# A change to a kernel

A Trainium2 kernel in raw Bass. Each change is traced through the code before it is run; then its result is given, and at the end why.

## The inputs

The reference program's inputs, by name, type and shape:

~~~text
L0_attn_x: float32 [4, 1024, 128]
L0_attn_qkv_w: float32 [384, 128]
L0_attn_temperature: float32 [16, 1, 1]
L0_attn_proj_w: float32 [128, 128]
L0_attn_proj_b: float32 [128]
L0_ffn_weight_q: int8 [128, 128]
L0_ffn_weight_scale: float32 [128]
L0_ffn_bias: float32 [128]
L1_attn_Wq: float32 [128, 128]
L1_attn_Wk: float32 [128, 128]
L1_attn_Wv: float32 [128, 128]
L1_attn_q_gamma: float32 [8]
L1_attn_q_beta: float32 [8]
L1_attn_k_gamma: float32 [8]
L1_attn_k_beta: float32 [8]
L1_attn_Wo: float32 [128, 128]
L1_attn_bo: float32 [128]
L1_ffn_w_gate: int32 [384, 128]
L1_ffn_w_up: int32 [384, 128]
L1_ffn_w_down: int32 [128, 384]
~~~

## The kernel

This version passes the check below. Parts that the changes do not touch are left out, as marked.

~~~python
from contextlib import ExitStack
import numpy as np
import concourse.bass as bass
from concourse import mybir
ALU = mybir.AluOpType
ACT = mybir.ActivationFunctionType
AX = mybir.AxisListType
F32 = mybir.dt.float32
F32R = mybir.dt.float32r
BF16 = mybir.dt.bfloat16
I32 = mybir.dt.int32
I8 = mybir.dt.int8
P = 128
B, S, C = 4, 1024, 128
H, D = 16, 8
GH = 4
GB = H // GH
HR = P // GH
SR = HR // 2
HALF = 512
NH2 = S // HALF
KT = S // P
TC = HALF // P
NCH = B * S // HALF
HID = 384
NJ = HID // P
PARTS = 2
PRODUCTS = PARTS * PARTS
SLOTS = 3
PS = 6
KB = 3
VB = 4
BK = HALF // 32
ACC, SIDE = 6, 7
LN_EPS = 1e-5
# ... lines 36 to 41 stand in the diff
PASSES = [(layer, c // NH2, c % NH2, g) for layer, c in CHUNKS for g in range(GB)]
NP = len(PASSES)
def keys_of(layer, qh):
    return HALF * (qh + 1) if layer else S
def pass_steps(layer, qh):
# ... lines 47 to 54 left out
STEPS = []
# ... lines 56 to 62 left out
NS = len(STEPS)
# ... lines 64 to 101 left out
FIRST_KEYS = [("prep", 1, "pe", "qkT", 1), ("prep", 1, "dve", "scale_q", 0), ("prep", 1, "dve", "temp", 0),
              ("prep", 1, "pe", "qkT", 0)]
def side_order():
# ... lines 105 to 110 left out
        after = first_slot(passes_of(0, c // NH2 * NH2 - NH2 - 1)[-1]) + 3 if c >= 2 * NH2 else 0
        jobs.append(dict(name="prep", c=c, after=after, due=first_slot(passes_of(0, c // NH2 * NH2)[0]) - 4))
    for c in range(NCH):
        after = LAST_STEP[passes_of(0, c)[-1]] + 4
        jobs.append(dict(name="mid", c=c, after=after, due=min(first_slot(passes_of(1, c)[0]) - 4, after + 28)))
    for c in range(NCH - 1):
        after = LAST_STEP[passes_of(1, c)[-1]] + 4
# ... lines 118 to 120 left out
        j.update(n=0, ready=0.0)
# ... lines 122 to 127 left out
    for s in range(2, NS + 1):
# ... lines 129 to 136 left out
        done = False
        late = []
        for p in range(1, NP, 2):
# ... lines 140 to 147 left out
            if g == GB - 1 and LAST_STEP[p] + 3 == s:
                out[s].append((None, p, "pe", "proj", p))
                dve, lag, done = max(dve, at[s + 1] + 1.0) + 0.7, lag + 1.0, True
        for j in live:
# ... lines 152 to 167 left out
            done = True
# ... lines 169 to 203 left out
    for name, c, e, what, k in [x for items in SIDE_ORDER for x in items] + END_ORDER:
# ... lines 205 to 215 left out
def check_order():
    for p, (layer, b, qh, g) in enumerate(PASSES):
        job = ("prep", "mid")[layer]
# ... lines 219 to 221 left out
        for c in range((b + 2) * NH2, min((b + 3) * NH2, NCH)):
            assert slot_of(job, c, "qkv", TC - 1) > max(FIRST[p - VB + 1], 0) + 3 if p >= VB else True, (p, c)
    outs = [slot_of("last", c, "ln_out_y", 1) for c in range(NCH)]
# ... lines 225 to 227 left out
class Chain:
    def __init__(self, eng, sem):
        self.eng, self.sem, self.n = eng, sem, 0
    def step(self, ins):
        self.n += 1
        ins.then_inc(self.sem, 1)
        return self.n
    def need(self):
        self.eng.wait_ge(self.sem, self.n)
    def link(self, ins):
        self.step(ins)
        self.need()
def bc(ap, shape):
    return ap.to_broadcast(shape)
def rsqrt_begin(v, ch, y, x, t):
    ch.link(v.tensor_scalar(t.bitcast(I32), x.bitcast(I32), 1, None, ALU.logical_shift_right))
    ch.link(v.tensor_scalar(y.bitcast(I32), t.bitcast(I32), -1.0, float(RSQRT_SEED), ALU.mult, ALU.add))
def rsqrt_newton(v, ch, y, x, t):
# ... lines 246 to 255 stand in the diff
    parts_dram = nc.dram_tensor("parts_scratch", (2, 2, B, GB * P, S), F32, kind="Internal").ap()
    shift_dram = nc.dram_tensor("shift_scratch", (GH * PARTS, HALF), F32, kind="Internal").ap()
    x_all = sb("x_all", [P, NCH, TC, C], F32)
    v_all = sb("v_all", [P, 2, 2, KT, C], F32)
    w_qkv = sb("w_qkv", [P, 2, 3 * C], F32)
    w_out = sb("w_out", [P, 2, C], F32)
    w_ffn8 = sb("w_ffn8", [P, C // 4], I32)
    w_ffn = sb("w_ffn", [P, C], BF16)
    w_hid_i = sb("w_hid_i", [P, 3, HID], I32)
# ... lines 265 to 272 stand in the diff
    ident = sb("ident", [P, P], F32)
    ident_b = sb("ident_b", [P, P], BF16)
    q_st = sb("q_st", [P, KB, HALF], F32R)
    k_st = sb("k_st", [P, KB, S], F32R)
    v_st = sb("v_st", [P, VB, KT, GH, HR], F32)
# ... lines 278 to 283 left out
    far_any = sb("far_any", [P, 1], I32)
    future = sb("future", [P, P], F32)
    row_max = sb("row_max", [P, GH, TC], F32)
    shift_parts = sb("shift_parts", [P, 4, GH, PARTS, TC], F32R)
    shiftT = sb("shiftT", [GH * PARTS * TC, P], F32)
# ... lines 289 to 292 left out
    warm = sb("warm", [P, HALF], BF16)
    squares = sb("squares", [P, C], F32)
    job = {}
    for name in ("prep", "mid"):
        job[name] = {
            "qkv": sb(f"{name}_qkv", [P, TC, 3 * C], F32), "sq": sb(f"{name}_sq", [P, TC, 2 * C], F32),
            "qk": sb(f"{name}_qk", [P, TC, 2 * C], F32), "st": sb(f"{name}_st", [P, 3, TC * 32], F32),
            "part": sb(f"{name}_part", [P, 2, PARTS, HALF], F32R),
        }
    tok = {}
    for name in ("mid", "last"):
        tok[name] = {
            "st": sb(f"{name}_tok", [P, 7, 2 * TC], F32), "bn": sb(f"{name}_bn", [P, TC, 6], F32),
            "y1": sb(f"{name}_y1", [P, TC, C], F32), "y2": sb(f"{name}_y2", [P, TC, C], F32),
        }
    yT = sb("yT", [P, HALF], F32)
    yTp = sb("yTp", [P, PARTS, HALF], F32R)
    cst = sb("cst", [P, 3, 2 * H], F32)
    yo = sb("yo", [P, TC, C], F32)
    xq = sb("xq", [P, TC, C], BF16)
    xqT = sb("xqT", [P, HALF], BF16)
    hT = sb("hT", [P, NJ, HALF], F32)
# ... lines 315 to 325 stand in the diff
    v_in, more_v_in = sem("v_in"), sem("more_v_in")
    scores_ready = sem("scores_ready")
    probs_ready = sem("probs_ready")
    masked = sem("masked")
    sums_ready = sem("sums_ready")
    sums_turned = sem("sums_turned")
    side_filled, side_read = sem("side_filled"), sem("side_read")
    x_in = [sem(f"x_in{n}") for n in range(2)]
    warm_ready, head_qkv, norms_ready = sem("warm_ready"), sem("head_qkv"), sem("norms_ready")
    head_turned, end_filled, h_ready, end_down = sem("head_turned"), sem("end_filled"), sem("h_ready"), sem("end_down")
    named = lambda what: {n: sem(f"{n}_{what}") for n in job}
    qkv_copied = named("qkv_copied")
    v_stored = named("v_stored")
    qk_ready = named("qk_ready")
    parts_ready = named("parts_ready")
    parts_out = named("parts_out")
    own = {n: sem(f"{n}_own") for n in ("prep", "mid", "last", "turn")}
    xq_ready = sem("xq_ready")
    attn_ready, norm_ready = sem("attn_ready"), {n: sem(f"{n}_norm") for n in tok}
    tanh_ready, out_ready, y_out = sem("tanh_ready"), sem("out_ready"), sem("y_out")
    row_scores, row_read, shift_made = sem("row_scores"), sem("row_read"), sem("shift_made")
    shiftT_ps, shift_copied, shift_own = sem("shiftT_ps"), sem("shift_copied"), sem("shift_own")
# ... lines 348 to 361 stand in the diff
        def load_x(c):
            if c >= 2:
                sp.wait_ge(qkv_copied["prep"], c - 1)
            sp.dma_start(xT[:, c % 2, :], a["xT"][:, c * HALF:(c + 1) * HALF]).then_inc(x_in[c % 2], 16)
        def rows(p, u, dst, cols, done):
            layer, b, qh, g = PASSES[p]
            sp.dma_start(dst.bitcast(F32), parts_dram[layer, u, b, g * P:(g + 1) * P, cols]).then_inc(done, 16)
        def load_rows(p):
            layer, b, qh, g = PASSES[p]
            sp.wait_ge(parts_out[layer_job[layer]], 16 * NOUT * chunks_needed(layer, b, qh))
            if p >= KB:
                sp.wait_ge(scores_ready, 2 * FIRST[p - KB + 1])
            keys = keys_of(layer, qh)
            rows(p, 1, k_st[:, p % KB, 0:keys], slice(0, keys), rows_in[p % KB])
            rows(p, 0, q_st[:, p % KB, :], slice(qh * HALF, (qh + 1) * HALF), rows_in[p % KB])
        def store_parts(name, c, u):
            sp.wait_ge(parts_ready[name], c * 2 + (2 - u))
            view = parts_dram[layer_job.index(name), u, c // NH2].rearrange("(r y) s -> r y s", y=PRODUCTS)
            for p in range(PARTS):
                y = slice(p, PRODUCTS, PARTS) if u else slice(p * PARTS, (p + 1) * PARTS)
                sp.dma_start(view[:, y, (c % NH2) * HALF:(c % NH2 + 1) * HALF],
                             bc(buffers(name, c)["part"][:, u, p, :].bitcast(F32).unsqueeze(1), [P, PARTS, HALF])
                             ).then_inc(parts_out[name], 16)
# ... lines 385 to 391 stand in the diff
                         (w_out[:, 0, :], a["w0_proj"]), (w_out[:, 1, :], a["w1_out"]),
                         (w_ffn8[:], a["w0_ffn"]), (w_hid_i[:, 0, :], a["w_gate"]),
# ... lines 394 to 426 stand in the diff
            sp.wait_ge(shift_out, p * 16 + 16)
            for h in range(GH):
                sp.dma_start(shift_st[h * HR:h * HR + PARTS, :].bitcast(F32),
                             shift_dram[h * PARTS:(h + 1) * PARTS, :]).then_inc(shift_in, 16)
        todo = [(first_slot(p), 0, "shifts", p, None) for p in range(NP)]
        for p in range(1, NP):
# ... lines 433 to 438 stand in the diff
            for c in range(2 if name == "prep" else 0, NCH):
                for u in (1, 0):
                    todo.append((slot_of(name, c, "qkT", u) + 1, 1, name, c, u))
        for c in range(NCH):
            todo.append((slot_of("last", c, "ln_out_y", 1) + (1 if c < NCH - 2 else 0.0005), 4, "out", c, None))
        todo.sort(key=lambda x: x[:2])
        def steps(shifted):
            for _, _, what, n, u in todo:
                if what == "shifts":
                    if shifted:
# ... lines 449 to 454 stand in the diff
                    store_out(n)
                else:
                    store_parts(what, n, u)
        with sp.If(far_scores > 0):
            steps(True)
        with sp.Else():
            steps(False)
        sp.wait_ge(y_out, 16 * NCH)
        for name in job:
            sp.wait_ge(parts_out[name], 16 * NOUT * NCH)
    @block.gpsimd
    def _(pool):
        g_ = nc.gpsimd
        g_.memset(ident[:], 0.0).then_inc(pool_consts, 1)
        pool.wait_ge(pool_consts, 1)
        g_.affine_select(out=ident[:], in_=ident[:], compare_op=ALU.not_equal, fill=1.0, base=0,
# ... lines 471 to 473 left out
        g_.memset(v_st[:, 0, :, :, D:D + 1], 1.0).then_inc(pool_consts, 1)
        def store_v(name, c):
            pool.wait_ge(qkv_copied[name], c + 1)
            g_.tensor_copy(v_all[:, layer_job.index(name), c // NH2 % 2, tiles_of(c), :],
                           buffers(name, c)["qkv"][:, :, 2 * C:3 * C]).then_inc(v_stored[name], 1)
        def copy_v(p, t):
            layer, b, qh, g = PASSES[p]
            return g_.tensor_copy(v_st[:, p % VB, t, :, p % 2 * SR:p % 2 * SR + D], v_all[:, layer, b % 2, t, g * GH * D:(g + 1) * GH * D]
                                  .rearrange("p t (h d) -> p t h d", d=D))
        def load_v(p):
# ... lines 484 to 486 left out
            pool.wait_ge(v_stored[layer_job[layer]], chunks_needed(layer, b, qh))
            copy_v(p, slice(0, keys_of(layer, qh) // P)).then_inc(v_in, 1)
        def mask(s):
            for pr in range(2):
                k = 2 * s + pr
                pool.wait_ge(probs_ready, k + 1)
# ... lines 493 to 500 stand in the diff
        pool.wait_ge(v_stored["prep"], 2)
        copy_v(0, slice(TC, KT)).then_inc(more_v_in, 1)
        g_.memset(v_st[:, 1:VB], 0.0).then_inc(pool_consts, 1)
        g_.memset(future[:], 0.0).then_inc(pool_consts, 1)
        pool.wait_ge(pool_consts, 6)
        g_.memset(v_st[:, 1:VB:2, :, :, SR + D:SR + D + 1], 1.0).then_inc(pool_consts, 1)
        g_.memset(v_st[:, 2, :, :, D:D + 1], 1.0).then_inc(pool_consts, 1)
        g_.affine_select(out=future[:], in_=future[:], compare_op=ALU.is_ge, fill=-1e38, base=0,
                         pattern=[[-1, P]], channel_multiplier=1).then_inc(pool_consts, 1)
        g_.tensor_copy(ident_b[:], ident[:]).then_inc(pool_consts, 1)
# ... lines 511 to 513 left out
        todo = [(s + 1, 0, "mask", s) for s in range(NS) if STEPS[s][4]]
        for p in range(1, NP):
            layer, b, qh, g = PASSES[p]
            got = [slot_of(layer_job[layer], c, "qkv", TC - 1) for c in range(chunks_needed(layer, b, qh))]
            todo.append((max([FIRST[p - VB + 1] + 2 if p >= VB else 0] + [s + 1 for s in got]), 2, "load", p))
        for name in job:
            for c in range(2 if name == "prep" else 0, NCH):
                todo.append((slot_of(name, c, "qkv", TC - 1) + 1, 1, name, c))
        todo.sort(key=lambda x: x[:2])
        for _, _, what, n in todo:
# ... lines 524 to 527 left out
            else:
                store_v(what, n)
    @block.scalar
    def _(act):
        def tanh(c, j):
# ... lines 533 to 562 stand in the diff
            for pr in range(2):
                k = 2 * s + pr
                if pr == 0 and s >= PS // 2:
                    act.wait_ge(sums_ready, s - PS // 2 + 1)
                act.wait_ge(scores_ready, k + 1)
# ... lines 568 to 575 left out
        for name, c, e, what, j in END_ORDER:
            if what == "gate":
                tanh(c, j)
        for j in range(NJ):
            act.wait_ge(end_filled, 2 * j + 1)
            nc.scalar.activation(th_of(j), ps[:, 2 * j, :], ACT.Tanh, scale=0.5 / 127).then_inc(tanh_ready, 1)
    @block.tensor
    def _(pe):
        mm, tp = nc.tensor.matmul, nc.tensor.transpose
        def turn4(src, dst, idn):
            for t in range(TC):
                last_ = tp(dst[:, t * P:(t + 1) * P], src(t), idn[:])
            return last_
        def gates():
            pe.wait_ge(side_read, FILL["last", NCH - 1, "normT", 0] + 1)
# ... lines 591 to 604 left out
        def stage(name, c, what, k):
            if what == "gates":
                return gates()
            if what == "downs":
                return downs()
            fill = FILL[name, c, what, k]
            if fill:
                pe.wait_ge(side_read, fill)
            if what == "proj":
                layer, b, qh, g = PASSES[k]
                if k == GB - 1:
                    pe.wait_ge(late_consts, 1)
                pe.wait_ge(attn_ready, k // GB + 1)
                for t in range(TC):
                    last_ = mm(side[:, t * P:(t + 1) * P], attn[:, t * P:(t + 1) * P], w_out[:, layer, :],
                               start=True, stop=True)
            elif what == "normT":
                pe.wait_ge(norm_ready[lane(name, c)], norm_number(name, c))
                last_ = turn4(lambda t: x_all[:, c, t, :] if name == "mid" else tok[lane(name, c)]["y1"][:, t, :], side, ident)
            elif what == "xqT":
                pe.wait_ge(xq_ready, c + 1)
                last_ = turn4(lambda t: xq[:, t, :], side_b, ident_b)
            elif what == "ffn":
                for t in range(TC):
                    last_ = mm(side[:, t * P:(t + 1) * P], xqT[:, t * P:(t + 1) * P], w_ffn[:], start=True, stop=True)
            elif what == "qkv":
                src = xT[:, c % 2] if name == "prep" else yT
                if name == "prep" and k == 0:
                    pe.wait_ge(x_in[c % 2], c // 2 * 16 + 16)
                last_ = mm(side[:, 0:3 * C], src[:, k * P:(k + 1) * P], w_qkv[:, 0 if name == "prep" else 1, :],
                           start=True, stop=True)
            elif what == "qkT":
                pe.wait_ge(qk_ready[name], 2 * c + 2 - k)
                last_ = turn4(lambda t: buffers(name, c)["qk"][:, t, k * C:(k + 1) * C], side, ident)
            elif what in ("gate", "up"):
                for n in range(PARTS):
                    last_ = mm(side, w_hid[:, 0 if what == "gate" else 1, k * P:(k + 1) * P], yTp[:, n, :],
                               start=(n == 0), stop=(n == PARTS - 1))
            elif what == "down":
                for j in range(NJ):
                    last_ = mm(side[:, k * P:(k + 1) * P], hT[:, j, k * P:(k + 1) * P],
                               w_down[:, j * P:(j + 1) * P], start=(j == 0), stop=(j == NJ - 1))
            last_.then_inc(side_filled, 1)
        def scores(k, shifted):
            p, kt, lo, w, m, first, last = STEPS[k // 2]
            if k % 2 == 0 and first:
                pe.wait_ge(rows_in[p % KB], 32 * (p // KB + 1) + (32 * PRODUCTS - 32 if p % KB == 0 else 0))
                if shifted:
                    shifts(p)
            if k % 2 == 0 and p == 0 and kt == TC:
                pe.wait_ge(more_rows_in, 16 * PRODUCTS)
# ... lines 656 to 666 left out
        def sums(s):
# ... lines 668 to 678 left out
            for h in range(GH):
                last_ = mm(acc[HR * h:HR * (h + 1), lo:HALF], v_st[:, p % VB, kt, h, :],
# ... lines 681 to 683 left out
        def shifts(p):
# ... lines 685 to 688 left out
            if p == 0:
                pe.wait_ge(more_rows_in, 16 * PRODUCTS)
                pe.wait_ge(pool_consts, POOL_CONSTS + 1)
            for r in range(NR):
# ... lines 693 to 697 left out
                for kh in range(-(-keys // HALF)):
                    w = min(HALF, keys - kh * HALF)
                    last_ = mm(ps[:, 2 * (r % 2) + kh, 0:w], q_st[row, p % KB, t * P:(t + 1) * P],
                               k_st[row, p % KB, kh * HALF:kh * HALF + w], start=True, stop=True)
                last_.then_inc(row_scores, 1)
# ... lines 703 to 711 stand in the diff
            for t in range(TC):
# ... lines 713 to 725 stand in the diff
                    if e == "pe":
                        stage(name, c, what, k)
# ... lines 728 to 733 stand in the diff
                        scores(k, shifted)
                pending = s > 1 and STEPS[s - 1][5] and STEPS[s - 1][0] % 2 == 0
# ... lines 736 to 752 stand in the diff
        tt, ts, stt = v.tensor_tensor, v.tensor_scalar, v.scalar_tensor_tensor
        chain = {n: Chain(dve, own[n]) for n in own}
        cc = Chain(dve, sem("consts_own"))
# ... lines 756 to 765 stand in the diff
            m, t = cst[:, 0, :], cst[:, 1, :]
            ch.link(v.tensor_reduce(m[:, 0:1], tfac[:].rearrange("p h d -> p (h d)"), AX.X, ALU.max,
                                    apply_absolute_value=True))
            ch.link(ts(far[:, 0:1], m[:, 0:1], BOUND, None, ALU.is_gt))
            ch.link(v.tensor_reduce(m[:, 2:4], gb[:, 0, :, :], AX.X, ALU.max, apply_absolute_value=True))
            ch.link(tt(t[:, 0:2 * D], gb[:, 1, :, :].rearrange("p u d -> p (u d)"),
# ... lines 772 to 781 stand in the diff
        def later_consts(what, k):
            ch = cc
            full, half = [P, KT, 2, D], [P, KT, 2, D // 2]
            by_pos = lambda n, j: gb[:, n, :, j].unsqueeze(1)
            turned_beta = job["mid"]["sq"][:, 0, 0:KT * 2 * D].rearrange("p (t u d) -> p t u d", t=KT, u=2)
            if what == "weights":
                dve.wait_ge(late_in, 16 * NLATE)
# ... lines 789 to 791 left out
            elif what == "centre":
                heads = w_qkv[:, 1, 0:2 * C].rearrange("p (h d) -> p h d", d=D)
                mean = cst[:, 2, :]
                ch.link(v.tensor_reduce(mean, heads, AX.X, ALU.add))
                ch.link(ts(mean, mean, 1.0 / D, None, ALU.mult))
                ch.step(tt(heads, heads, bc(mean.unsqueeze(2), [P, 2 * H, D]), ALU.subtract))
            elif k == 0:
                cos = bc(rope[:, :, 0:1, :], full)
                ch.step(tt(rot[:, 0], cos, bc(by_pos(0, slice(0, D)), full), ALU.mult))
                ch.step(tt(rot[:, 2], cos, bc(by_pos(1, slice(0, D)), full), ALU.mult))
            else:
# ... lines 803 to 809 left out
                dve.sem_inc(late_consts, 1)
        side_t = side.rearrange("p (t c) -> p t c", t=TC)
        def layernorm(name, what, src, dst):
            ch, s_, bn = chain[name], tok[name]["st"], tok[name]["bn"]
            if what == "ln_stats":
                for t in range(TC):
                    ch.step(v.bn_stats(bn[:, t, :], src[:, t, :]))
                ch.need()
            elif what == "ln_aggr":
# ... lines 819 to 822 left out
                ch.link(ts(s_[:, 1, 0:TC], mv[:, :, 1], LN_EPS, None, ALU.add))
            elif what == "ln_rs1":
                rsqrt_begin(v, ch, s_[:, 2, 0:TC], s_[:, 1, 0:TC], s_[:, 3, 0:TC])
                rsqrt_newton(v, ch, s_[:, 2, 0:TC], s_[:, 1, 0:TC], s_[:, 3, 0:TC])
            elif what == "ln_rs2":
                for _ in range(2):
                    rsqrt_newton(v, ch, s_[:, 2, 0:TC], s_[:, 1, 0:TC], s_[:, 3, 0:TC])
            else:
                for t in range(TC):
                    ch.step(ts(dst[:, t, :], src[:, t, :], s_[:, 0, 2 * t:2 * t + 1], s_[:, 2, t:t + 1],
                               ALU.subtract, ALU.mult))
                ch.need()
# ... lines 835 to 840 stand in the diff
                per = lambda k: s_[:, k, 0:n].rearrange("p (t u) -> p t u", u=2)
                wide = [P, TC, 2, C]
            else:
                by = lambda x: x.rearrange("p t (h d) -> p t h d", d=D)
                per = lambda k: s_[:, k, 0:n].rearrange("p (t h) -> p t h", t=TC)
                wide = [P, TC, 2 * H, D]
            by_u = lambda x: x.rearrange("p t (u h d) -> p t u h d", u=2, d=D)
            table = lambda k, d: bc(rot[:, k, tiles_of(c), :, d].unsqueeze(3), [P, TC, 2, H, d.stop - d.start])
            if what == "square":
                ch.link(tt(sq[:], qk, qk, ALU.mult))
            elif what == "norms":
                ch.link(v.tensor_reduce(per(0), by(sq[:]), AX.X, ALU.add))
            elif what == "rs1":
                if name == "prep":
                    ch.link(ts(s_[:, 0, 0:n], s_[:, 0, 0:n], 1e-24, None, ALU.max))
                else:
                    ch.link(ts(s_[:, 0, 0:n], s_[:, 0, 0:n], 1.0 / D, LN_EPS, ALU.mult, ALU.add))
                rsqrt_begin(v, ch, s_[:, 1, 0:n], s_[:, 0, 0:n], s_[:, 2, 0:n])
                rsqrt_newton(v, ch, s_[:, 1, 0:n], s_[:, 0, 0:n], s_[:, 2, 0:n])
            elif what == "rs2":
                for _ in range(2):
                    rsqrt_newton(v, ch, s_[:, 1, 0:n], s_[:, 0, 0:n], s_[:, 2, 0:n])
            elif what == "scale":
                ch.link(tt(by(out[:] if name == "prep" else qk), by(qk), bc(per(1).unsqueeze(3), wide), ALU.mult))
                if name == "prep":
                    dve.sem_inc(qk_ready[name], 1)
            elif what in ("scale_q", "scale_k"):
# ... lines 868 to 870 left out
                if u:
                    dve.sem_inc(qk_ready[name], 1)
            elif what == "temp":
                ch.link(tt(out[:, :, 0:C], out[:, :, 0:C],
                           bc(tfac[:].rearrange("p h d -> p (h d)").unsqueeze(1), [P, TC, C]), ALU.mult))
                dve.sem_inc(qk_ready[name], 1)
            elif what == "rope0":
                ch.link(tt(by_u(sq[:]), by_u(qk), table(0, slice(0, D)), ALU.mult))
            elif what == "rope1":
                for k in range(2):
                    d = slice(k * (D // 2), (k + 1) * (D // 2))
                    ch.step(tt(by_u(out[:])[:, :, :, :, d], by_u(qk)[:, :, :, :, 1 - k::2], table(1, d), ALU.mult))
                ch.need()
            elif what == "rope2":
                ch.link(tt(out[:], out[:], sq[:], ALU.add))
            else:
                ch.link(tt(by_u(out[:]), by_u(out[:]), table(2, slice(0, D)), ALU.add))
                dve.sem_inc(qk_ready[name], 2)
        def whole_chunk(what, p):
            layer, b, qh, g = PASSES[p]
            c, ch = b * NH2 + qh, chain["turn"]
            if what == "turn":
# ... lines 893 to 896 left out
                ch.link(v.reciprocal(rd[:], got_[:, :, :, D]))
                ch.link(tt(heads_t[:].rearrange("p (k g d) -> p k g d", g=GB, d=D)[:, :, g - 1:g + 1, :], got_[:, :, :, 0:D],
                           bc(rd[:].unsqueeze(3), [P, BK, 2, D]), ALU.mult))
            elif what == "yT":
                v.transpose(attn[:], heads_t[:]).then_inc(attn_ready, 1)
# ... lines 902 to 907 stand in the diff
            if name == "consts":
                later_consts(what, k)
            elif what in ("square", "norms", "rs1", "rs2", "scale", "scale_q", "scale_k", "temp", "rope0", "rope1", "rope2", "rope3"):
                rows_norm(name, c, what)
            elif name is None:
                whole_chunk(what, k)
            else:
                ln = lane(name, c)
                ch, y1, y2, s_ = chain[ln], tok[ln]["y1"], tok[ln]["y2"], tok[ln]["st"]
                if what == "ln_out":
                    layernorm(ln, what, x_all[:, c], y1)
                    if name == "last":
                        dve.sem_inc(norm_ready[ln], 1)
                elif what == "ln_out_x":
                    layernorm(ln, what, y2, x_all[:, c])
                    dve.sem_inc(norm_ready[ln], 1)
                elif what == "ln_out_y":
# ... lines 925 to 927 left out
                    dve.sem_inc(out_ready, 1)
# ... lines 929 to 939 left out
                elif what == "round":
                    ch.link(ts(y2[:], y2[:], -128.0, MAGIC, ALU.max, ALU.add))
                    ch.link(ts(xq[:], y2[:], -MAGIC, None, ALU.add))
                    dve.sem_inc(xq_ready, 1)
# ... lines 944 to 947 left out
        def end_gates():
            for j in range(NJ):
                dve.wait_ge(tanh_ready, NJ * (NCH - 1) + j + 1)
                chain["last"].link(stt(out=th_of(j), in0=th_of(j), scalar=1.0, in1=ps[:, 2 * j, :], op0=ALU.add, op1=ALU.mult))
                dve.wait_ge(end_filled, 2 * j + 2)
                stt(out=hT[:, j, :], in0=ps[:, 2 * j + 1, :], scalar=0.5 / 127 ** 3, in1=th_of(j), op0=ALU.mult,
                    op1=ALU.mult).then_inc(h_ready, 1)
# ... lines 955 to 961 left out
        def read(name, c, what, k):
# ... lines 963 to 969 left out
            if what == "proj":
                layer, b, qh, g = PASSES[k]
                x = x_all[:, b * NH2 + qh, :, :]
                tt(x, side_t, x, ALU.add).then_inc(side_read, 1)
                got()
            elif what == "normT" and name == "last":
                ch = chain[lane(name, c)]
                ch.link(v.tensor_copy(yTp[:, 0, :], side))
                tt(yTp[:, 1, :], side, yTp[:, 0, :].bitcast(F32), ALU.subtract).then_inc(side_read, 1)
# ... lines 979 to 990 left out
            elif what == "qkv":
                if k == 0 and c:
                    dve.wait_ge(v_stored[name], c)
                if k == 0 and (name, c) == ("mid", 0):
                    dve.wait_ge(v_stored["prep"], 2)
                v.tensor_copy(job[name]["qkv"][:, k, :], side[:, 0:3 * C]).then_inc(side_read, 1)
                if k == TC - 1:
                    got()
                    dve.sem_inc(qkv_copied[name], 1)
            elif what == "qkT":
                part, ch = buffers(name, c)["part"], chain[name]
                if k == 1 and c and (name, c) != ("prep", 1):
                    dve.wait_ge(parts_out[name], c * (16 * NOUT))
                if k == 1 and (name, c) == ("mid", 0):
                    dve.wait_ge(parts_out["prep"], 2 * (16 * NOUT))
                    dve.wait_ge(more_rows_in, 16 * PRODUCTS)
                if k == 1 and (name, c) == ("prep", 2):
                    dve.wait_ge(rows_in[0], 32 * PRODUCTS)
                ch.link(v.tensor_copy(part[:, k, 0, :], side))
                tt(part[:, k, 1, :], side, part[:, k, 0, :].bitcast(F32), ALU.subtract).then_inc(side_read, 1)
                got()
                dve.sem_inc(parts_ready[name], 1)
            elif what == "gate":
                dve.wait_ge(tanh_ready, c * NJ + (k + 1))
                stt(out=th[:], in0=th[:], scalar=1.0, in1=side, op0=ALU.add,
                    op1=ALU.mult).then_inc(side_read, 1)
                got()
            elif what == "up":
                stt(out=hT[:, k, :], in0=side, scalar=0.5 / 127 ** 3, in1=th[:], op0=ALU.mult,
                    op1=ALU.mult).then_inc(side_read, 1)
            elif what == "down":
                b = tok[lane(name, c)]
                tt(b["y2"][:, k, :], side_t[:, k, :], b["y1"][:, k, :], ALU.add).then_inc(side_read, 1)
                if k == TC - 1:
                    got()
        def shifts(p):
# ... lines 1027 to 1030 left out
            for r in range(NR):
# ... lines 1032 to 1034 left out
                row = ps[:, 2 * (r % 2):2 * (r % 2) + 2, :].rearrange("p a s -> p (a s)")
                if layer:
                    ch.link(tt(row[:, keys - P:keys], row[:, keys - P:keys], future[:], ALU.add))
# ... lines 1038 to 1042 left out
            tt(shift_parts[:, 0, :, 1, :], m, shift_parts[:, 0, :, 0, :].bitcast(F32),
               ALU.subtract).then_inc(shift_made, 1)
            dve.wait_ge(shiftT_ps, p + 1)
            ch.link(v.tensor_copy(shiftT[:], ps[0:GH * PARTS * TC, 4, 0:P]))
            dve.sem_inc(shift_copied, 1)
        def units(items):
            for name, c, e, what, k in items:
                read(name, c, what, k) if e == "pe" else piece(name, c, what, k)
        first_consts()
        flags()
        for c in range(2):
# ... lines 1054 to 1060 stand in the diff
                rows_norm("prep", c, "temp")
# ... lines 1062 to 1069 stand in the diff
            if shifted:
                units(FIRST_KEYS)
            for s in range(NS + 1):
                if shifted:
                    for p in range(NP):
                        if first_slot(p) == s:
                            shifts(p)
                units([x for x in SIDE_ORDER[s] if not (shifted and x in FIRST_KEYS)])
            units(END_ORDER)
        counted = {n: ch.n for n, ch in chain.items()}
        counted_consts = cc.n
        with dve.If(far_scores > 0):
            steps(True)
        for n, ch in chain.items():
            ch.n = counted[n]
        cc.n = counted_consts
        with dve.Else():
            steps(False)
def rope_table():
    pos = np.arange(S, dtype=np.float32)[:, None]
    di = np.arange(0, D, 2, dtype=np.float32) / np.float32(D)
    theta = pos * np.exp(-di * np.float32(np.log(10000.0)), dtype=np.float32)
    cos = np.repeat(np.cos(theta), 2, axis=1)
    sin = np.repeat(np.sin(theta), 2, axis=1)
    sin[:, :D // 2] *= -1
    return np.ascontiguousarray(np.concatenate([cos, sin], axis=1), dtype=np.float32)
def rows_by_pass(w):
    return w.reshape(GB, GH, D, C).transpose(1, 0, 2, 3).reshape(P, C)
def kernel(**inputs):
    import concourse.bacc as bacc
    from concourse.bass_utils import run_bass_kernel_spmd as run
    g = {k: np.asarray(v) for k, v in inputs.items()}
    x = g["L0_attn_x"].reshape(B * S, C)
    arrays = {
        "x": x, "xT": x.T,
        "w0_qkv": g["L0_attn_qkv_w"].T, "w0_proj": rows_by_pass(g["L0_attn_proj_w"].T), "w0_ffn": g["L0_ffn_weight_q"].T,
# ... lines 1106 to 1116 stand in the diff
    arrays["w0_ffn"] = arrays["w0_ffn"].view(np.int32)
    nc = bacc.Bacc("TRN2", target_bir_lowering=False, num_devices=1)
    a = {k: nc.dram_tensor("in_" + k, v.shape, mybir.dt.from_np(v.dtype), kind="ExternalInput").ap() for k, v in arrays.items()}
    a["out"] = nc.dram_tensor("out", (B * S, C), F32, kind="ExternalOutput").ap()
    with ExitStack() as ctx:
        program(nc, a, ctx)
    got = run(nc, [{"in_" + k: v for k, v in arrays.items()}], core_ids=[0])
    return got.results[0]["out"].reshape(B, S, C)
~~~

## The check

Each version is built for the chip and then run in the instruction-level simulator with its race detector on. The run must end, and the outputs must be finite and agree with the reference within bounds. A version can fail by a data race, a semaphore race, a deadlock, NaN or inf, wrong values, a read of memory that it has not written, or a refusal by the build. The simulator fills memory that was never written with NaN and refuses most reads of bytes that still belong to an earlier tile.

## Change 1, to the kernel above

~~~diff
--- before.py
+++ after.py
@@ -36,6 +36,7 @@
 MAGIC = float(3 << 22)
 RSQRT_SEED = 0x5F3759DF
 BOUND = 60.0
+MARGIN = 1.01
 NR = GH * TC
 CHUNKS = [(0, 0), (0, 1), (0, 2), (0, 3), (1, 0), (0, 4), (1, 1), (0, 5),
           (1, 2), (0, 6), (1, 3), (0, 7), (1, 4), (1, 5), (1, 6), (1, 7)]
@@ -246,10 +247,6 @@
     ch.link(v.scalar_tensor_tensor(out=t, in0=y, scalar=-0.5, in1=y, op0=ALU.mult, op1=ALU.mult))
     ch.link(v.tensor_tensor(t, t, x, ALU.mult))
     ch.link(v.scalar_tensor_tensor(out=y, in0=t, scalar=1.5, in1=y, op0=ALU.add, op1=ALU.mult))
-def rsqrt(v, ch, y, x, t):
-    rsqrt_begin(v, ch, y, x, t)
-    for _ in range(3):
-        rsqrt_newton(v, ch, y, x, t)
 def program(nc, a, ctx):
     sb = lambda n, s, d: ctx.enter_context(nc.sbuf_tensor(n, s, d))
     sem = lambda n: ctx.enter_context(nc.semaphore(n))
@@ -265,8 +262,9 @@
     w_hid = sb("w_hid", [P, 2, HID], F32R)
     w_down = sb("w_down", [P, HID], F32)
     vecs = sb("vecs", [P, 4, C], F32)
-    temp = sb("temp", [P, H], F32)
-    gb = sb("gb", [P, 2, 2, D], F32)
+    small = sb("small", [P, H + 4 * D], F32)
+    temp = small[:, 0:H]
+    gb = small[:, H:H + 4 * D].rearrange("p (n u d) -> p n u d", n=2, u=2)
     rope = sb("rope", [P, KT, 2, D], F32)
     rot = sb("rot", [P, 3, KT, 2, D], F32)
     tfac = sb("tfac", [P, H, D], F32)
@@ -315,11 +313,13 @@
     th = sb("th", [P, HALF], F32)
     ps = ctx.enter_context(nc.psum_tensor("ps", [P, 8, HALF], F32))
     acc, side = ps[:, ACC, :], ps[:, SIDE, :]
+    head_bank = {1: ps[:, TC, :], 0: ps[:, TC + 1, :]}
     side_b = side.bitcast(BF16)[:, 0:HALF]
     def slot(k):
         q = k % SLOTS
         return ps[:, 2 * q:2 * q + 2, :]
     w_in, small_in, late_in = sem("w_in"), sem("small_in"), sem("late_in")
+    x_first_in, x_rest_in, head_copied = sem("x_first_in"), sem("x_rest_in"), sem("head_copied")
     pool_consts, flags_made, late_consts = sem("pool_consts"), sem("flags_made"), sem("late_consts")
     rows_in = [sem(f"rows_in{n}") for n in range(KB)]
     more_rows_in = sem("more_rows_in")
@@ -348,14 +348,17 @@
     shift_out, shift_in = sem("shift_out"), sem("shift_in")
     NOUT = 2 * PARTS
     POOL_CONSTS = 11
-    WARM = 10
-    NLATE = 12 + NCH
+    WARM = (10, 7, 2, 15)
+    NLATE = 9
     layer_job = ("prep", "mid")
     buffers = lambda name, c: job["mid" if (name, c) == ("prep", 1) else name]
     th_of = lambda j: th[:] if j == 0 else th_end[j - 1]
     tiles_of = lambda c: slice((c % NH2) * TC, (c % NH2 + 1) * TC)
     def chunks_needed(layer, b, qh):
         return b * NH2 + (NH2 if layer == 0 else qh + 1)
+    def first_rows(eng, u, dst, y):
+        part = job["prep"]["part"][0:P // PRODUCTS, u, y % PARTS if u else y // PARTS, :]
+        eng.dma_start(dst[y:P:PRODUCTS, 0, 0:HALF].bitcast(F32), part.bitcast(F32)).then_inc(rows_in[0], 16)
     block = ctx.enter_context(nc.Block())
     @block.sync
     def _(sp):
@@ -385,7 +388,6 @@
         def store_out(c):
             sp.wait_ge(out_ready, c + 1)
             sp.dma_start(a["out"][c * HALF:(c + 1) * HALF, :].rearrange("(t p) c -> p t c", p=P), yo[:]).then_inc(y_out, 16)
-        sp.dma_start(w_qkv[:, 0, :], a["w0_qkv"]).then_inc(w_in, 16)
         load_x(0)
         load_x(1)
         for dst, src in ((w_qkv[:, 1, :], a["w1_qkv"]),
@@ -394,33 +396,24 @@
                          (w_hid_i[:, 1, :], a["w_up"]),
                          (w_hid_i[:, 2, :].rearrange("p (j c) -> p j c", j=NJ),
                           a["w_down"].rearrange("(j p) c -> p j c", p=P)),
-                         (vecs[:, 0, :], a["b_proj"].partition_broadcast(P)),
-                         (vecs[:, 1, :], a["s_ffn"].partition_broadcast(P)),
-                         (vecs[:, 2, :], a["b_ffn"].partition_broadcast(P)),
-                         (vecs[:, 3, :], a["b_out"].partition_broadcast(P)),
+                         (vecs[:].rearrange("p n c -> p (n c)"), a["vecs"].partition_broadcast(P)),
                          (rope[:].rearrange("p t a d -> p t (a d)"), a["rope"].rearrange("(t p) a -> p t a", p=P))):
             sp.dma_start(dst, src).then_inc(late_in, 16)
         load_x(2)
-        sp.wait_ge(parts_ready["prep"], 1)
-        for y in range(PRODUCTS):
-            sp.dma_start(k_st[y:P:PRODUCTS, 0, 0:HALF].bitcast(F32),
-                         job["prep"]["part"][0:P // PRODUCTS, 1, y % PARTS, :].bitcast(F32)).then_inc(rows_in[0], 16)
+        for u, dst in ((1, k_st), (0, q_st)):
+            sp.wait_ge(parts_ready["prep"], 2 - u)
+            for y in range(PRODUCTS // 2):
+                first_rows(sp, u, dst, y)
         store_parts("prep", 0, 1)
         store_parts("prep", 0, 0)
+        sp.wait_ge(flags_made, 1)
+        far_scores = sp.value_load(far_any[0:1, 0:1], min_val=0, max_val=1)
         sp.wait_ge(parts_ready["prep"], 3)
         for y in range(PRODUCTS):
             sp.dma_start(k_st[y:P:PRODUCTS, 0, HALF:S].bitcast(F32),
                          job["mid"]["part"][0:P // PRODUCTS, 1, y % PARTS, :].bitcast(F32)).then_inc(more_rows_in, 16)
         store_parts("prep", 1, 1)
-        for c in range(2):
-            sp.dma_start(x_all[:, c, :, :], a["x"][c * HALF:(c + 1) * HALF, :]
-                         .rearrange("(t p) c -> p t c", p=P)).then_inc(late_in, 16)
         store_parts("prep", 1, 0)
-        for c in range(2, NCH):
-            sp.dma_start(x_all[:, c, :, :], a["x"][c * HALF:(c + 1) * HALF, :]
-                         .rearrange("(t p) c -> p t c", p=P)).then_inc(late_in, 16)
-        sp.wait_ge(flags_made, 1)
-        far_scores = sp.value_load(far_any[0:1, 0:1], min_val=0, max_val=1)
         def shift_rows(p):
             sp.wait_ge(shift_copied, p + 1)
             sp.dma_start(shift_dram.rearrange("r (t q) -> (r t) q", q=P), shiftT[:]).then_inc(shift_out, 16)
@@ -433,6 +426,7 @@
             layer, b, qh, g = PASSES[p]
             parts = [slot_of(layer_job[layer], c, "qkT", 0) for c in range(chunks_needed(layer, b, qh))]
             todo.append((max([first_slot(p - KB + 1) + 2 if p >= KB else 1] + [s + 1 for s in parts]), 3, "rows", p, None))
+        todo += [(10 + 2 * c, 5, "x_all", c, None) for c in range(NCH)]
         for c in range(3, NCH):
             todo.append((slot_of("prep", c - 1, "qkv", TC - 1) + 1, 2, "x", c, None))
         for name in job:
@@ -449,6 +443,9 @@
                         shift_rows(n)
                 elif what == "rows":
                     load_rows(n)
+                elif what == "x_all":
+                    sp.dma_start(x_all[:, n, :, :], a["x"][n * HALF:(n + 1) * HALF, :]
+                                 .rearrange("(t p) c -> p t c", p=P)).then_inc(x_rest_in if n else x_first_in, 16)
                 elif what == "x":
                     load_x(n)
                 elif what == "out":
@@ -493,8 +490,8 @@
                 block_ = probs[:, k % PS, :, 0:P]
                 g_.affine_select(out=block_, in_=block_, compare_op=ALU.is_ge, fill=0.0, base=0,
                                  pattern=[[0, 2], [1, P]], channel_multiplier=-1).then_inc(masked, 1)
-        store_v("prep", 0)
-        pool.wait_ge(v_stored["prep"], 1)
+        pool.wait_ge(qkv_copied["prep"], 1)
+        pool.sem_inc(v_stored["prep"], 1)
         pool.wait_ge(pool_consts, 4)
         copy_v(0, slice(0, TC)).then_inc(v_in, 1)
         store_v("prep", 1)
@@ -533,30 +530,28 @@
             act.wait_ge(side_filled, FILL["last", c, "gate", j] + 1)
             nc.scalar.activation(th[:], side, ACT.Tanh, scale=0.5 / 127).then_inc(tanh_ready, 1)
         def head():
-            for dst, src in ((temp[:], a["temp"].partition_broadcast(P)),
-                             (gb[:, 0, 0, :], a["q_gamma"].partition_broadcast(P)),
-                             (gb[:, 0, 1, :], a["k_gamma"].partition_broadcast(P)),
-                             (gb[:, 1, 0, :], a["q_beta"].partition_broadcast(P)),
-                             (gb[:, 1, 1, :], a["k_beta"].partition_broadcast(P))):
-                act.dma_start(dst, src).then_inc(small_in, 16)
-            done = 0
-            for c in range(2):
-                j = buffers("prep", c)
-                for t in range(TC):
-                    act.wait_ge(head_qkv, c * TC + t + 1)
-                    bank = ps[:, c * TC + t, 0:3 * C]
-                    for u in range(2):
-                        if done:
-                            act.wait_ge(norms_ready, done)
-                        nc.scalar.activation(squares[:], bank[:, u * C:(u + 1) * C], ACT.Square,
-                                             accum_out=j["st"][:, 0, 2 * t + u:2 * t + u + 1]).then_inc(norms_ready, 1)
-                        done += 1
-                    copied = nc.scalar.activation(j["qkv"][:, t, :], bank, ACT.Copy)
-                copied.then_inc(qkv_copied["prep"], 1)
-            act.wait_ge(parts_ready["prep"], 2)
-            for y in range(PRODUCTS):
-                act.dma_start(q_st[y:P:PRODUCTS, 0, :].bitcast(F32),
-                              job["prep"]["part"][0:P // PRODUCTS, 0, y // PARTS, :].bitcast(F32)).then_inc(rows_in[0], 16)
+            act.dma_start(w_qkv[:, 0, :], a["w0_qkv"]).then_inc(w_in, 16)
+            act.dma_start(small[:], a["small"].partition_broadcast(P)).then_inc(small_in, 16)
+            def square(c, t):
+                for u in range(2):
+                    done = 2 * (c * TC + t) + u
+                    if done:
+                        act.wait_ge(norms_ready, done)
+                    nc.scalar.activation(squares[:], ps[:, c * TC + t, u * C:(u + 1) * C], ACT.Square,
+                                         accum_out=buffers("prep", c)["st"][:, 0, 2 * t + u:2 * t + u + 1]).then_inc(norms_ready, 1)
+            for t in range(TC):
+                act.wait_ge(head_qkv, t + 1)
+                square(0, t)
+            nc.scalar.activation(v_all[:, 0, 0, tiles_of(0), :], ps[:, 0:TC, 2 * C:3 * C], ACT.Copy).then_inc(qkv_copied["prep"], 1)
+            for t in range(TC):
+                act.wait_ge(head_qkv, TC + t + 1)
+                square(1, t)
+                nc.scalar.activation(buffers("prep", 1)["qkv"][:, t, :], ps[:, TC + t, 0:3 * C], ACT.Copy).then_inc(
+                    head_copied if t < TC - 1 else qkv_copied["prep"], 1)
+            for u, dst in ((1, k_st), (0, q_st)):
+                act.wait_ge(parts_ready["prep"], 2 - u)
+                for y in range(PRODUCTS // 2, PRODUCTS):
+                    first_rows(act, u, dst, y)
         head()
         for s in range(NS):
             p, kt, lo, w, m, first, last = STEPS[s]
@@ -703,9 +698,11 @@
             pe.wait_ge(shift_made, p + 1)
             tp(ps[:, 4, 0:P], shift_parts[:].bitcast(F32).rearrange("p z h a t -> p (z h a t)"), ident[:]).then_inc(shiftT_ps, 1)
             pe.wait_ge(shift_in, 64 * (p + 1))
+        def keep_warm(n, bank):
+            for _ in range(n):
+                mm(ps[:, bank, :], warm[:, 0:P], warm[:], start=True, stop=True)
         pe.wait_ge(warm_ready, 1)
-        for n in range(WARM):
-            mm(ps[:, SIDE, :], warm[:, 0:P], warm[:], start=True, stop=True)
+        keep_warm(WARM[0], SIDE)
         pe.wait_ge(w_in, 16)
         for c in range(2):
             pe.wait_ge(x_in[c], 16)
@@ -713,13 +710,15 @@
                 mm(ps[:, c * TC + t, 0:3 * C], xT[:, c, t * P:(t + 1) * P], w_qkv[:, 0, :],
                    start=True, stop=True).then_inc(head_qkv, 1)
         pe.wait_ge(pool_consts, 2)
-        pe.wait_ge(qkv_copied["prep"], 1)
         for u in (1, 0):
+            pe.wait_ge(head_copied, 2 - u)
+            keep_warm(WARM[2 - u], TC + 1 - u)
             pe.wait_ge(qk_ready["prep"], 2 - u)
-            turn4(lambda t: job["prep"]["qk"][:, t, u * C:(u + 1) * C], ps[:, u, :], ident).then_inc(head_turned, 1)
+            turn4(lambda t: job["prep"]["qk"][:, t, u * C:(u + 1) * C], head_bank[u], ident).then_inc(head_turned, 1)
         pe.wait_ge(qkv_copied["prep"], 2)
         pe.wait_ge(flags_made, 1)
         far_scores = pe.value_load(far_any[0:1, 0:1], min_val=0, max_val=1)
+        keep_warm(WARM[3], SIDE)
         def steps(shifted):
             if shifted:
                 for name, c, e, what, k in FIRST_KEYS:
@@ -728,6 +727,8 @@
             pe.wait_ge(parts_ready["prep"], 2)
             for k in range(SLOTS):
                 scores(k, shifted)
+            if not shifted:
+                stage("prep", 1, "qkT", 1)
             for s in range(NS + 1):
                 for k in (2 * s + 3, 2 * s + 4):
                     if k < 2 * NS:
@@ -736,17 +737,18 @@
                 if s and not pending:
                     sums(s - 1)
                 for name, c, e, what, k in SIDE_ORDER[s]:
-                    if e == "pe" and not (shifted and (name, c, e, what, k) in FIRST_KEYS):
+                    if e == "pe" and (name, c, e, what, k) != FIRST_KEYS[0] and \
+                            not (shifted and (name, c, e, what, k) in FIRST_KEYS):
                         stage(name, c, what, k)
                 if s and pending:
                     sums(s - 1)
             for name, c, e, what, k in END_ORDER:
                 if e == "pe":
                     stage(name, c, what, k)
-        with pe.If(far_scores > 0):
+        with pe.If(far_scores < 1):
+            steps(False)
+        with pe.Else():
             steps(True)
-        with pe.Else():
-            steps(False)
     @block.vector
     def _(dve):
         v = nc.vector
@@ -756,10 +758,10 @@
         shift_chain = Chain(dve, shift_own)
         def first_consts():
             v.memset(warm[:], 0.0).then_inc(warm_ready, 1)
-            dve.wait_ge(small_in, 16 * 5)
+            dve.wait_ge(small_in, 16)
             ch = cc
-            ch.link(v.reciprocal(temp[:], temp[:]))
-            ch.link(ts(tfac[:], bc(temp[:].unsqueeze(2), [P, H, D]), 1.0 / D, None, ALU.mult))
+            ch.link(v.reciprocal(temp, temp))
+            ch.link(ts(tfac[:], bc(temp.unsqueeze(2), [P, H, D]), 1.0 / D, None, ALU.mult))
             ch.link(ts(gb[:, :, 0, :], gb[:, :, 0, :], float(D) ** -0.5, None, ALU.mult))
         def flags():
             ch = cc
@@ -772,10 +774,11 @@
                        gb[:, 1, :, :].rearrange("p u d -> p (u d)"), ALU.mult))
             ch.link(v.tensor_reduce(m[:, 4:6], t[:, 0:2 * D].rearrange("p (u d) -> p u d", d=D), AX.X, ALU.add))
             ch.link(ts(m[:, 4:6], m[:, 4:6], 1e-30, None, ALU.max))
-            rsqrt(v, ch, m[:, 6:8], m[:, 4:6], m[:, 8:10])
+            rsqrt_begin(v, ch, m[:, 6:8], m[:, 4:6], m[:, 8:10])
+            rsqrt_newton(v, ch, m[:, 6:8], m[:, 4:6], m[:, 8:10])
             ch.link(tt(m[:, 4:6], m[:, 4:6], m[:, 6:8], ALU.mult))
             ch.link(stt(out=m[:, 2:4], in0=m[:, 2:4], scalar=float(D) ** 0.5, in1=m[:, 4:6], op0=ALU.mult, op1=ALU.add))
-            ch.link(stt(out=m[:, 1:2], in0=m[:, 2:3], scalar=2.0, in1=m[:, 3:4], op0=ALU.mult, op1=ALU.mult))
+            ch.link(stt(out=m[:, 1:2], in0=m[:, 2:3], scalar=2.0 * MARGIN, in1=m[:, 3:4], op0=ALU.mult, op1=ALU.mult))
             ch.link(ts(far[:, 1:2], m[:, 1:2], BOUND, None, ALU.is_gt))
             ch.link(tt(far_any[:], far[:, 0:1], far[:, 1:2], ALU.max))
             dve.sem_inc(flags_made, 1)
@@ -835,6 +838,8 @@
         def rows_norm(name, c, what):
             j, ch = buffers(name, c), chain[name]
             qk, sq, out, s_ = j["qkv"][:, :, 0:2 * C], j["sq"], j["qk"], j["st"]
+            if (name, c) == ("prep", 0):
+                qk = ps[:, 0:TC, 0:2 * C]
             n = TC * (2 if name == "prep" else 2 * H)
             if name == "prep":
                 by = lambda x: x.rearrange("p t (u c) -> p t u c", c=C)
@@ -902,6 +907,9 @@
             else:
                 if p == GB - 1:
                     dve.wait_ge(late_in, 16 * NLATE)
+                    dve.wait_ge(x_first_in, 16)
+                elif p == 2 * GB - 1:
+                    dve.wait_ge(x_rest_in, 16 * (NCH - 1))
                 ch.link(tt(x_all[:, c, :, :], x_all[:, c, :, :],
                            bc(vecs[:, 3 * layer, :].unsqueeze(1), [P, TC, C]), ALU.add))
         def piece(name, c, what, k):
@@ -1054,7 +1062,8 @@
             dve.wait_ge(norms_ready, 2 * TC * (c + 1))
             for what in ("rs1", "rs2"):
                 rows_norm("prep", c, what)
-            dve.wait_ge(qkv_copied["prep"], c + 1)
+            if c:
+                dve.wait_ge(qkv_copied["prep"], 2)
             rows_norm("prep", c, "scale_k")
             if c == 0:
                 rows_norm("prep", c, "scale_q")
@@ -1062,8 +1071,8 @@
                 for u in (1, 0):
                     dve.wait_ge(head_turned, 2 - u)
                     part = job["prep"]["part"]
-                    chain["prep"].link(v.tensor_copy(part[:, u, 0, :], ps[:, u, :]))
-                    chain["prep"].link(tt(part[:, u, 1, :], ps[:, u, :], part[:, u, 0, :].bitcast(F32), ALU.subtract))
+                    chain["prep"].link(v.tensor_copy(part[:, u, 0, :], head_bank[u]))
+                    chain["prep"].link(tt(part[:, u, 1, :], head_bank[u], part[:, u, 0, :].bitcast(F32), ALU.subtract))
                     dve.sem_inc(parts_ready["prep"], 1)
         far_scores = dve.value_load(far_any[0:1, 0:1], min_val=0, max_val=1)
         def steps(shifted):
@@ -1106,11 +1115,9 @@
         "w1_qkv": np.concatenate([g["L1_attn_Wq"].T, g["L1_attn_Wk"].T, g["L1_attn_Wv"].T], axis=1),
         "w1_out": rows_by_pass(g["L1_attn_Wo"].T),
         "w_gate": g["L1_ffn_w_gate"].T, "w_up": g["L1_ffn_w_up"].T, "w_down": g["L1_ffn_w_down"].T,
-        "temp": g["L0_attn_temperature"].reshape(H),
-        "b_proj": g["L0_attn_proj_b"], "s_ffn": g["L0_ffn_weight_scale"], "b_ffn": g["L0_ffn_bias"],
-        "b_out": g["L1_attn_bo"],
-        "q_gamma": g["L1_attn_q_gamma"], "q_beta": g["L1_attn_q_beta"],
-        "k_gamma": g["L1_attn_k_gamma"], "k_beta": g["L1_attn_k_beta"],
+        "vecs": np.concatenate([g["L0_attn_proj_b"], g["L0_ffn_weight_scale"], g["L0_ffn_bias"], g["L1_attn_bo"]]),
+        "small": np.concatenate([g["L0_attn_temperature"].reshape(H), g["L1_attn_q_gamma"], g["L1_attn_k_gamma"],
+                                 g["L1_attn_q_beta"], g["L1_attn_k_beta"]]),
         "rope": rope_table(),
     }
     arrays = {k: np.ascontiguousarray(v) for k, v in arrays.items()}
~~~

### Trace

**Step 1. The diff, hunk by hunk.**
- `MARGIN` is added and `rsqrt` is removed.
- `temp` and `gb` become views of `small` [128, 48].
- `head_bank` = {1: bank 4, 0: bank 5}.
- New semaphores: `x_first_in`, `x_rest_in`, `head_copied`.
- `WARM` becomes a tuple, `NLATE` = 9, and `first_rows` writes `k_st`/`q_st` slot 0 on `rows_in[0]`.
- SP: the `w_qkv[:,0]` load leaves; four `vecs` loads become one; half of `first_rows` is issued here; `value_load` moves up; the `x_all` loads move into `todo`.
- Pool: `store_v("prep", 0)` is replaced by a wait on `qkv_copied` and `sem_inc(v_stored)`.
- ACT `head`: loads `w_qkv` and `small`; squares; one copy of V from banks 0–3 to `v_all`; chunk 1 copies increment `head_copied`; half of `first_rows`.
- PE: `keep_warm` three more times; head transposes go to `head_bank`; `stage("prep",1,"qkT",1)` is hoisted; the `If` is inverted.
- DVE: the `small_in` wait is 16; `flags` does one Newton step; `qk` for ("prep",0) is read from `ps[:, 0:TC, 0:2*C]`; waits on the `x_*_in` semaphores; the `qkv_copied` wait is dropped for c = 0; `head_bank` reads.
- Host: `vecs` and `small` are concatenated.

**Step 2. Counts and layouts.** `late_in` loads: w1_qkv, w0_proj, w1_out, w0_ffn, w_gate, w_up, w_down, vecs, rope = 9, equal to `NLATE`. The old 12 is 9 − 1 + 4, which agrees. `small` is temp(16), q_gamma, k_gamma, q_beta, k_beta; `gb[n,u]` with n = gamma/beta and u = q/k matches the old destinations. `vecs` keeps the order b_proj, s_ffn, b_ffn, b_out. `rows_in[0]`: SP 2×2 plus ACT 2×2 = 8 DMAs = 128, and `scores` waits for 32 + (128 − 32) = 128 at p = 0. In `first_rows`, u = 1 gives `y % PARTS` and u = 0 gives `y // PARTS`, the old indices. All of these agree.

**Step 3. ACT and DVE on banks 0–3 for chunk 0.** ACT issues `square(0,t)` for t = 0..3, raising `norms_ready` to 8. It then issues `activation(v_all[...], ps[:, 0:TC, 2*C:3*C], ACT.Copy).then_inc(qkv_copied["prep"], 1)`, which reads banks 0–3 on all 128 partitions.

DVE at c = 0 runs `dve.wait_ge(norms_ready, 8)`, then rs1 and rs2 on `st` in SBUF. With `if c:` false it skips the `qkv_copied` wait and goes to `rows_norm("prep", 0, "scale_k")`. There `qk = ps[:, 0:TC, 0:2 * C]`. The body of `scale_k` is left out (868–870); the printed `scale` branch reads `by(qk)`, and `qk` is the only raw q/k source for this chunk because ACT no longer fills `job["prep"]["qkv"]` for chunk 0. So DVE reads banks 0–3, columns 128..255 and then 0..127.

Does anything order DVE's reads after ACT's V copy? `norms_ready` = 8 fires on the last square, which precedes the copy. The copy's completion is `qkv_copied["prep"]` = 1, and the only DVE wait on it at this point was the line removed. `first_consts` and `flags` wait on `small_in` only. The two reads are therefore unordered on the same bank × quadrant, at disjoint columns. The Trainium skill, "PSUM — Partial Sum Buffer", states that two different engines on one bank × quadrant collide even when both read and the columns are disjoint. About eleven small linked DVE ops usually separate them in time, but no semaphore does. This is an unguarded PSUM bank conflict.

**Step 4. Banks 4 and 5 as `head_bank`.** Chunk 1's qkv tiles sit in banks 4..7. ACT at t = 0 squares bank 4 and copies it with `head_copied` → 1; t = 1 copies bank 5 → 2; t = 2 → 3; t = 3 increments `qkv_copied` → 2. PE at u = 1 waits for `head_copied ≥ 1`, then `keep_warm(WARM[1]=7, TC+1-1 = 4)`, then the transposes into bank 4. At u = 0 it waits for `≥ 2`, then `keep_warm(2, 5)`, then bank 5. Each bank's copy has completed first.

The two squares of bank 4 precede the copy on ACT's queue; no wait sits between the second square (`norms_ready` = 10) and the copy, so that order rests on ACT's FIFO queue alone. The passing version leaned on it too. DVE reads `head_bank[u]` after `head_turned ≥ 2−u`, and PE meanwhile writes only the other bank. Closed by those waits.

**Step 5. `keep_warm(WARM[3], SIDE)` and the hoisted stage.** Bank 7 is written after `pe.wait_ge(qkv_copied["prep"], 2)`, which is the copy of bank 7. The hoisted stage waits on `side_read ≥ fill` if `fill` is nonzero, and on `qk_ready ≥ 2·1+2−1 = 3`. DVE gives 3 from `scale_k` at c = 1, which needs `norms_ready` = 16, `qkv_copied` = 2 and, earlier in DVE's stream, `head_turned` = 2; ACT's head raises the first two and PE raises `head_turned` ahead of the hoisted stage, so there is no cycle. The fill order stays right only if this item is the first PE item of `SIDE_ORDER`; the lines building `SIDE_ORDER` and `FILL` are left out. The skip condition removes the duplicate in both branches.

**Step 6. Scores over banks 0–5.** `pe.wait_ge(parts_ready["prep"], 2)` precedes `scores(0..2)`. DVE increments it after its linked reads of banks 0–3, 4 and 5. ACT's reads are covered by `qkv_copied` = 2. Ordered.

**Step 7. `qkv_copied` and `v_stored`.** `qkv_copied["prep"]` gets two increments from ACT, as before. Pool waits for 1, so `v_all[:,0,0,0:4]` is written before `copy_v(0, 0:4)`. `pool.sem_inc(v_stored, 1)` follows that wait, and `store_v("prep",1)` makes 2 later in Pool's stream. `load_x(2)` waits for `qkv_copied ≥ 1`, which follows the chunk 0 matmuls through `head_qkv` = 4. The count holds.

**Step 8. `x_all` loads.** They are issued in SP's `todo` at slots 10, 12, …, 24, with priority 5. DVE waits for `x_first_in` = 16 at p = 3 and `x_rest_in` = 16·7 = 112 at p = 7; both are full totals. Layer 0 passes have 8 key tiles, so pass 3 is near slot 24–32 and pass 7 near 56–64, later than the issue slots. The step tables are left out, but these figures show no cycle. The first read of `x_all[c]` is this bias add, behind the waits.

**Step 9. Flags and operands.** One Newton step leaves an error near 0.2 %, used only for the `BOUND` comparison and covered by `MARGIN`. SP's earlier `flags_made` wait depends on `small_in` alone. The DVE `tt` takes one PSUM tensor input; the ACT copy reads a [128,4,128] PSUM pattern and writes SBUF. `w_in` is still one DMA of 16, now from ACT, an HWDGE queue. `temp` is written through `small` before `small_in` = 16. These are legal.

**Step 10. Weighing.** Counts, layouts and the bank 4, 5 and 7 handovers close on printed waits. One pair stays open on every schedule as a matter of ordering: ACT's V copy from banks 0–3 against DVE's `scale_k`/`scale_q` reads of the same banks, after removal of `dve.wait_ge(qkv_copied["prep"], 1)`. It occurs in the head, before any unseen schedule matter. A pass would need the detector to ignore a read-against-read pair on one bank. The forecast is a data race reported as a PSUM bank conflict.

Verdict before the run: it fails with a data race (chance of passing: 35 in 100).

### Result

The version failed with a data race.

~~~text
PsumBankConflict: PSUM bank conflict (core 0): DVE READ(ps) and the earlier Activation READ(ps) both use PSUM bank 0, partitions 0-31, and nothing orders them: the earlier instruction is Activation instruction #11 and engine DVE is only synchronized with Activation instructions through #10.
Prior Instruction I-2068 : ACT Activation out=[dt.float32@v_all_set:[[4096, 128], [1, 512]]] in=[dt.float32@ps_set+256:[[4096, 128], [512, 4], [1, 128]], 0, 1, 0] func=ActivationFunctionType.Copy  update:S[prep_qkv_copied]++1
Current Instruction I-21251 : DVE TensorTensor wait:S[prep_own]>=12 out=[dt.float32@prep_qk_set+128:[[1024, 128], [256, 4], [1, 128]]] in=[dt.float32@ps_set+128:[[4096, 128], [512, 4], [1, 128]], dt.float32@prep_st_set+129:[[384, 128], [2, 4], [0, 128]]] op=AluOpType.mult  update:S[prep_own]++1
~~~

## Trying a fix

Step 3 found this fault: Activation instruction #11 is the V copy from `ps_set+256`, and the DVE multiply is `scale_k` at `ps_set+128`, synchronized only through #10, the last chunk 0 square. DVE must wait for `qkv_copied["prep"]` = 1 before `scale_k`.

~~~diff
--- before.py
+++ after.py
@@ -1063,6 +1063,5 @@
             for what in ("rs1", "rs2"):
                 rows_norm("prep", c, what)
-            if c:
-                dve.wait_ge(qkv_copied["prep"], 2)
+            dve.wait_ge(qkv_copied["prep"], c + 1)
             rows_norm("prep", c, "scale_k")
             if c == 0:
~~~

The V copy itself raises `qkv_copied["prep"]` to 1, so the restored wait puts its reads of banks 0 to 3 before both DVE scalings, and chunk 1 still waits for 2. No cycle arises, since the copy needs only the four matmuls and the squares. The remaining risk is a fault that the early stop hid: the hoisted `qkT` stage rests on unprinted fill order, and the later loads were never reached. A pass is the likelier result. Chance of passing: 80 in 100.

The patched version passed the check.

The patched version passed, so with `dve.wait_ge(qkv_copied["prep"], c + 1)` the reported pair is ordered and nothing hidden behind it failed the check; it was not run on a chip. The patch cures the fault. It gives up only the overlap of the V copy with DVE's chunk 0 scalings. The copy could instead go ahead of `square(0, 3)`, under the `norms_ready` wait, which was not tried. No hunk was tested alone.

## Why change 1 failed

The rule is in the Trainium skill, "PSUM — Partial Sum Buffer": two engines on one bank × 32-partition quadrant at once collide, reads against reads and disjoint columns included. In the original kernel `scale_k` was protected twice: its q/k source was the SBUF copy, and it stood behind `dve.wait_ge(qkv_copied["prep"], c + 1)`.

On a chip an overlap would raise `PSUM_COLLISION` and give the readers wrong data, per that page; twelve linked DVE ops precede `scale_k`, so whether the overlap occurs is a matter of timing (not run).

The trace in hindsight. Step 3 decided it: it named both reads, the removed wait and the bank rule. The printed rs1 and rs2 give 1 + 2 + 3 + 6 = 12 linked ops, matching `wait:S[prep_own]>=12`, so "About eleven" is short: twelve. Step 4's "PE meanwhile writes only the other bank" is too narrow: `keep_warm(WARM[3], SIDE)` can also write bank 7 while DVE reads `head_bank`, which is still a different bank. The result settles that `scale_k`, whose body is left out, reads `qk`, and that read-against-read pairs are reported. Step 5 rested on left-out `SIDE_ORDER` and `FILL`, step 8 on guessed slots; those lines, and step 4's square-to-copy order, stand unchanged in the patched version.

To carry over. When a change lets a second engine read a PSUM bank in place of an SBUF copy, list every other engine's access to the same bank and 32-partition quadrants, reads and other columns included, and check that waits or explicit drains, and what follows from them, still order each one before or after the new read, for example directly, through a later compute instruction of the same engine, through a `sem_inc` that the accessing engine sends behind its own wait, or through another engine that has waited for it.
